# Seven-product q/k projection for later batches: placement of the combining additions relative to the deferred rope step

A Trainium2 kernel in Tile, reviewed for correctness before it was run.

## The reference

~~~python
import numpy as np
import jax
import jax.numpy as jnp
def _softmax(x, axis=-1):
    return jax.nn.softmax(x, axis=axis)
def _gelu(x):
    return jax.nn.gelu(x, approximate=True)
def _silu(x):
    return jax.nn.silu(x)
def _sigmoid(x):
    return jax.nn.sigmoid(x)
def _layernorm(x, axis=-1, eps=1e-05):
    m = jnp.mean(x, axis=axis, keepdims=True)
    v = jnp.var(x, axis=axis, keepdims=True)
    return (x - m) / jnp.sqrt(v + eps)
def _scatter_add(tgt, idx, src, axis=0):
    return tgt.at[idx].add(src)
def _segment_sum(src, seg, n):
    return jax.ops.segment_sum(src, seg, n)
kernel_name = 'mk_recurrent_d1_jaxref_r4_19e06c'
def setup_inputs(seed: int=0):
    np.random.seed(seed)
    _w = jnp.asarray
    def _L0_attn_setup():
        import jax, jax.numpy as jnp
        import numpy as np
        EMBED_DIM = 256
        NUM_HEADS = 16
        CONTEXT = 250
        MAX_PERIOD = 10000.0
        HEAD_DIM = EMBED_DIM // NUM_HEADS
        def _apply_rope(q, k):
            B, H, T, D = q.shape
            ds = jnp.arange(D // 2, dtype=jnp.float32)
            freqs = jnp.exp(ds * (-np.log(MAX_PERIOD) * 2.0 / D))
            ts = jnp.arange(T, dtype=jnp.float32)
            ang = ts[:, None] * freqs[None, :]
            cos = jnp.cos(ang)
            sin = jnp.sin(ang)
            def rot(x):
                xr = x.reshape(B, H, T, D // 2, 2)
                xa, xb = (xr[..., 0], xr[..., 1])
                ya = xa * cos - xb * sin
                yb = xa * sin + xb * cos
                return jnp.stack([ya, yb], axis=-1).reshape(B, H, T, D)
            return (rot(q), rot(k))
        key = jax.random.key(seed)
        k1, k2, k3 = jax.random.split(key, 3)
        B, T = (2, 512)
        query = jax.random.normal(k1, (B, T, EMBED_DIM), jnp.float32)
        in_proj_w = jax.random.normal(k2, (3 * EMBED_DIM, EMBED_DIM), jnp.float32) * EMBED_DIM ** (-0.5)
        out_proj_w = jax.random.normal(k3, (EMBED_DIM, EMBED_DIM), jnp.float32) * EMBED_DIM ** (-0.5)
        return {'query': query, 'in_proj_w': in_proj_w, 'out_proj_w': out_proj_w}
    _L0_attn_in = _L0_attn_setup()
    def _L0_ffn_setup():
        import jax, jax.numpy as jnp
        import numpy as np
        import math
        D_IN = 256
        FEATURES = (1024, 1024, 256)
        BATCH, SEQ = (8, 512)
        def _conn_dense(kernel_bool, x):
            w = jnp.where(kernel_bool, jnp.float32(1.0), jnp.float32(-1.0))
            return x @ w
        key = jax.random.key(seed)
        kx, kk0, kk1, kk2 = jax.random.split(key, 4)
        x = jax.random.normal(kx, (BATCH, SEQ, D_IN), dtype=jnp.float32)
        k0 = jax.random.randint(kk0, (2 * D_IN, FEATURES[0]), 0, 2).astype(jnp.bool_)
        k1 = jax.random.randint(kk1, (FEATURES[0], FEATURES[1]), 0, 2).astype(jnp.bool_)
        k2 = jax.random.randint(kk2, (FEATURES[1], FEATURES[2]), 0, 2).astype(jnp.bool_)
        s0 = jnp.asarray(1.0 / math.sqrt(2 * D_IN), dtype=jnp.float32)
        s1 = jnp.asarray(1.0 / math.sqrt(FEATURES[0]), dtype=jnp.float32)
        s2 = jnp.asarray(1.0 / math.sqrt(FEATURES[1]), dtype=jnp.float32)
        return {'x': x, 'k0': k0, 'k1': k1, 'k2': k2, 's0': s0, 's1': s1, 's2': s2}
    _L0_ffn_in = _L0_ffn_setup()
    _d = {'L0_attn_query': _L0_attn_in['query'], 'L0_attn_in_proj_w': _L0_attn_in['in_proj_w'], 'L0_attn_out_proj_w': _L0_attn_in['out_proj_w'], 'L0_ffn_k0': _L0_ffn_in['k0'], 'L0_ffn_k1': _L0_ffn_in['k1'], 'L0_ffn_k2': _L0_ffn_in['k2'], 'L0_ffn_s0': _L0_ffn_in['s0'], 'L0_ffn_s1': _L0_ffn_in['s1'], 'L0_ffn_s2': _L0_ffn_in['s2']}
    _x0 = _d['L0_attn_query']
    _d['L0_attn_query'] = jax.random.normal(jax.random.fold_in(jax.random.key(seed), 1), (8, 512, 256), dtype=_x0.dtype)
    del _x0
    return _d
def reference(L0_attn_query, L0_attn_in_proj_w, L0_attn_out_proj_w, L0_ffn_k0, L0_ffn_k1, L0_ffn_k2, L0_ffn_s0, L0_ffn_s1, L0_ffn_s2):
    def _L0_attn_ref(query, in_proj_w, out_proj_w):
        import jax, jax.numpy as jnp
        import numpy as np
        EMBED_DIM = 256
        NUM_HEADS = 16
        CONTEXT = 250
        MAX_PERIOD = 10000.0
        HEAD_DIM = EMBED_DIM // NUM_HEADS
        def _apply_rope(q, k):
            B, H, T, D = q.shape
            ds = jnp.arange(D // 2, dtype=jnp.float32)
            freqs = jnp.exp(ds * (-np.log(MAX_PERIOD) * 2.0 / D))
            ts = jnp.arange(T, dtype=jnp.float32)
            ang = ts[:, None] * freqs[None, :]
            cos = jnp.cos(ang)
            sin = jnp.sin(ang)
            def rot(x):
                xr = x.reshape(B, H, T, D // 2, 2)
                xa, xb = (xr[..., 0], xr[..., 1])
                ya = xa * cos - xb * sin
                yb = xa * sin + xb * cos
                return jnp.stack([ya, yb], axis=-1).reshape(B, H, T, D)
            return (rot(q), rot(k))
        B, T, E = query.shape
        H, D = (NUM_HEADS, HEAD_DIM)
        proj = query @ in_proj_w.T
        qkv = proj.reshape(B, T, 3, H, D)
        q = jnp.transpose(qkv[:, :, 0], (0, 2, 1, 3))
        k = jnp.transpose(qkv[:, :, 1], (0, 2, 1, 3))
        v = jnp.transpose(qkv[:, :, 2], (0, 2, 1, 3))
        q, k = _apply_rope(q, k)
        pos = jnp.arange(T)
        delta = pos[:, None] - pos[None, :]
        mask = (delta >= 0) & (delta < CONTEXT)
        scores = jnp.einsum('bhtd,bhsd->bhts', q, k) * D ** (-0.5)
        scores = jnp.where(mask[None, None, :, :], scores, jnp.finfo(scores.dtype).min)
        attn = jax.nn.softmax(scores, axis=-1)
        x = jnp.einsum('bhts,bhsd->bhtd', attn, v)
        x = jnp.transpose(x, (0, 2, 1, 3)).reshape(B, T, E)
        return x @ out_proj_w.T
    def _L0_ffn_ref(x, k0, k1, k2, s0, s1, s2):
        import jax, jax.numpy as jnp
        import numpy as np
        import math
        D_IN = 256
        FEATURES = (1024, 1024, 256)
        BATCH, SEQ = (8, 512)
        def _conn_dense(kernel_bool, x):
            w = jnp.where(kernel_bool, jnp.float32(1.0), jnp.float32(-1.0))
            return x @ w
        h = jnp.concatenate([x, -x], axis=-1)
        h = s0 * _conn_dense(k0, h)
        h = jax.nn.relu(h) * 2
        h = s1 * _conn_dense(k1, h)
        h = jax.nn.relu(h) * 2
        h = s2 * _conn_dense(k2, h)
        return h
    x = L0_attn_query
    xn = _layernorm(x, axis=-1)
    s = _L0_attn_ref(xn, L0_attn_in_proj_w, L0_attn_out_proj_w)
    g = _silu(_L0_ffn_ref(xn, L0_ffn_k0, L0_ffn_k1, L0_ffn_k2, L0_ffn_s0, L0_ffn_s1, L0_ffn_s2))
    x = x + s * g
    return x
~~~

## The kernel before

This version deadlocked:

~~~text
DeadlockException: Deadlock detected!
Tile u_q_2_1424 (needed by I-1427, InstTensorCopy from kernel.py::358) is waiting for a slot of tag 'u' of pool 'outs' (bufs=1); all of that tag's slots are held by u_k_2_1393.
If the tiles on a line above must be live at the same time, raise bufs= for their tag or give some of them another tag.
  line 1068, in kernel: with tile.TileContext(nc) as tc:
~~~

Parts that the change does not touch are left out, as marked.

~~~python
import heapq
import itertools
from contextlib import ExitStack
import concourse.bass as bass
import concourse.tile as tile
from concourse import mybir
from concourse.bass import ds, ts
from concourse.masks import make_identity
from concourse._compat import with_exitstack
F32 = mybir.dt.float32
F32R = mybir.dt.float32r
F16 = mybir.dt.float16
U8 = mybir.dt.uint8
AF = mybir.ActivationFunctionType
ALU = mybir.AluOpType
HEADS = 16
CONTEXT = 250
MAX_PERIOD = 10000.0
EPS = 1e-5
MASKED = -1e30
LEAST, MOST = 1e-20, 1e30
LEAST_VAR = 1e-7
X_SCALE = 2.0 ** -5
# ... lines 24 to 37 left out
):
    nc = tc.nc
    P = 128
    B, T, E = x.shape
    H = HEADS
    D = E // H
    NT = T // P
    EC = E // P
    F0, F1 = k0.shape[1], k1.shape[1]
    NF0, NF1 = F0 // P, F1 // P
    SEEN = (CONTEXT + P) // 2 * 2
    WIN = 3 * P
    NG = H // 4
    assert CONTEXT <= 2 * P and D == 16 and EC == 2 and NT == 4 and NG == 4
    const = ctx.enter_context(tc.tile_pool(name="const", bufs=1))
    xpool = ctx.enter_context(tc.tile_pool(name="xpool", bufs=1))
    one = ctx.enter_context(tc.tile_pool(name="one", bufs=1))
    stacks = ctx.enter_context(tc.tile_pool(name="stacks", bufs=2))
    turned = ctx.enter_context(tc.tile_pool(name="turned", bufs=1))
    work = ctx.enter_context(tc.tile_pool(name="work", bufs=2))
    small = ctx.enter_context(tc.tile_pool(name="small", bufs=4))
    hpool = ctx.enter_context(tc.tile_pool(name="hpool", bufs=1))
    probs = ctx.enter_context(tc.tile_pool(name="probs", bufs=7))
    dram = ctx.enter_context(tc.tile_pool(name="dram", bufs=2, space=bass.MemoryType.DRAM))
    PSUM = bass.MemoryType.PSUM
    ps_o = ctx.enter_context(tc.tile_pool(name="ps_o", bufs=1, space=PSUM))
    ps_b = ctx.enter_context(tc.tile_pool(name="ps_b", bufs=7, space=PSUM))
    def bank(name):
        return ps_b.tile([P, T], F32, tag="b", name=name)
    xs = {}
    def load_x(b, t):
        xs[b, t] = xpool.tile([P, E], F32, tag=f"x{t}", name=f"x_{b}_{t}")
# ... lines 70 to 72 left out
    raw_pool = raw.enter_context(tc.tile_pool(name="raw", bufs=1))
    s_sb = const.tile([P, 5], F32, name="s_sb")
    first_half, second_half = s_sb[:, 3:4], s_sb[:, 4:5]
    wqkv_sb = const.tile([P, EC, 3 * E], F32, name="wqkv_sb")
    wo_sb = const.tile([P, EC, E], F32, name="wo_sb")
    rope_sb = const.tile([P, 2, T], F32, name="rope_sb")
    kb0 = raw_pool.tile([P, 2 * EC, F0], U8, name="kb0")
    kb1 = raw_pool.tile([P, NF0, F1], U8, name="kb1")
    kb2 = raw_pool.tile([P, NF1, E], U8, name="kb2")
# ... lines 82 to 93 left out
    ident = const.tile([P, P], F32, name="ident")
    make_identity(nc, ident)
    ones = const.tile([P, NT], F32, name="ones")
    nc.gpsimd.memset(ones, 1.0)
    minus_half = const.tile([P, NT], F32, name="minus_half")
    nc.gpsimd.memset(minus_half, -0.5)
    v_pad = const.tile([P, NT, H // 2, 3, D], F32, name="v_pad")
    nc.gpsimd.memset(v_pad, 1.0)
    counts = const.tile([P, 3 * B], F32, name="counts")
    moments = const.tile([P, 2, 32], F32, name="moments")
    nc.gpsimd.memset(moments, 0.0)
    w0, w1, w2 = (
        const.tile(shape, F32R, name=f"w{i}_sb")
# ... lines 107 to 112 left out
    w_sums = const.tile([P, 4, 2, P], F32, name="w_sums")
    def of_w(c, half):
        return wqkv_sb[:, c, : 2 * E].rearrange("p (w a f) -> p w a f", w=2, a=2)[:, :, half]
    def sum_weights():
        s1, s2, s3, s4 = (w_sums[:, i] for i in range(4))
        sub = lambda out, a, b: nc.gpsimd.tensor_tensor(out, a, b, ALU.subtract)
        nc.gpsimd.tensor_tensor(s1, of_w(0, 1), of_w(1, 1), ALU.add)
        sub(s2, s1, of_w(0, 0))
        sub(s3, of_w(0, 0), of_w(0, 1))
        sub(s4, of_w(1, 0), s2)
    rows = const.tile([P, T], F32, name="rows")
    nc.vector.memset(rows, 1.0)
    sgn = const.tile([P, 3], F32, name="sgn")
    sgnx = const.tile([P, 1], F32, name="sgnx")
    sgn2 = const.tile([P, 3], F32, name="sgn2")
    sgnn = const.tile([P, 3], F32, name="sgnn")
    scales = const.tile([P, 2], F32, name="scales")
# ... lines 130 to 136 left out
    kd0 = raw_pool.tile([P, EC, F0], F16, name="kd0")
# ... lines 138 to 141 left out
    def make_w1(f, engine):
# ... lines 143 to 145 left out
        else:
            engine.tensor_scalar(w, k, sgn2[:, 1:2], sgnn[:, 1:2], ALU.mult, ALU.add)
    def make_w2():
        nc.gpsimd.tensor_scalar(w2, kb2, 4.0, -2.0, ALU.mult, ALU.add)
        mag = small.tile([P, 3], F32, tag="mag", name="mag")
        nc.vector.tensor_tensor(mag, s_sb[:, 0:3], sgn, ALU.mult)
# ... lines 152 to 157 left out
    SEQ = 42.0
# ... lines 159 to 161 left out
    def warm(count_):
        pw = ps_o.tile([P, P], F32, tag="po", name="warm")
# ... lines 164 to 167 left out
        def follow(at, more):
            for delay, f in more if isinstance(more, list) else ():
                heapq.heappush(due, (at + delay, next(count_), f))
        for _, cost, f in sorted(pieces, key=lambda piece: piece[0]):
            while due and due[0][0] <= clock:
                at, _, g = heapq.heappop(due)
                follow(at, g())
            more = f()
            clock += cost
            follow(clock, more)
        while due:
            at, _, g = heapq.heappop(due)
            follow(at, g())
    def stats(b):
        st = states[b] = {}
        n = 2 if b == 0 else NT
        mv = st["mv"] = moments[:, b % 2, : 3 * NT].rearrange("p (i t) -> p t i", t=NT)
        for t in range(NT):
            bn = small.tile([P, 6], F32, tag="bn", name=f"bn_{b}_{t}")
            nc.vector.bn_stats(bn, xs[b, t])
            nc.vector.bn_aggr(mv[:, t, 1:3], bn)
            if (t + 1) % n == 0:
                part = mv[:, t + 1 - n : t + 1, 0]
                nc.vector.tensor_scalar(part, mv[:, t + 1 - n : t + 1, 2], EPS, None, ALU.add)
                nc.gpsimd.tensor_tensor(part, part, minus_half[:, :n], ALU.pow)
        if b > 0:
            enough(b)
    def enough(b):
        mv = states[b]["mv"]
        nc.vector.scalar_tensor_tensor(
            mv[:, :, 2], mv[:, :, 2], LEAST_VAR, ones, ALU.is_ge, ALU.mult,
            accum_out=counts[:, 2 * B + b : 2 * B + b + 1],
        )
    raw_xT = {}
    def load_xT(b):
        raw_xT[b] = one.tile([P, EC, T], F32, tag="xT", name=f"xT_{b}")
        nc.sync.dma_start(raw_xT[b], x_t[b].rearrange("(c p) t -> p c t", p=P))
    def lay_down(b):
        turned_ = small.tile([P, 32], F32, tag="turned", name=f"moments_{b}")
        nc.vector.transpose(turned_, moments[:, b % 2])
        d = states[b]["moments"] = dram.tile([2 * NT, P], F32, tag="moments", name=f"d_{b}")
        for q in range(P // 32):
            nc.sync.dma_start(d[:, ts(q, 32)], turned_[32 * q : 32 * q + 2 * NT, :])
    def lay_over(b):
        st = states[b]
        of_all = st["of_all"] = turned.tile(
            [P, 2, T], F32, tag="mb", name=f"of_all_{b}", bufs=2
        )
        d = st["moments"].rearrange("(i t) p -> i (t p)", i=2)
        nc.sync.dma_start(of_all, d.partition_broadcast(P))
    def norm_turned(b, c):
        st = states[b]
        if c == 0:
            st["xT"] = raw_xT.pop(b)
            for p, dt in (("h", F16), ("l", F32R)):
                st["x" + p] = one.tile([P, EC, T], dt, tag="x" + p, name=f"x{p}_{b}")
        xT = st["xT"][:, c]
        for i, op in ((1, ALU.subtract), (0, ALU.mult)):
            nc.vector.tensor_tensor(xT, xT, st["of_all"][:, i], op)
        hi, lo = (st["x" + p][:, c] for p in "hl")
        if b > 1:
            sum_x(b, c)
        def low():
            nc.vector.scalar_tensor_tensor(lo, xT, sgnx, hi, ALU.mult, ALU.subtract)
        return [(3.2, lambda: nc.scalar.mul(hi, xT, sgnx)), (3.8, low)]
    def sum_x(b, c):
        st = states[b]
        if c == 0:
            st["x sums"] = turned.tile([P, 4, T // 2], F32, tag="hi", name=f"xs_{b}")
        t1, t2, t3, t4 = (st["x sums"][:, i] for i in range(4))
        x11, x12 = (st["xT"][:, 0, ts(k, T // 2)] for k in range(2))
        x21, x22 = (st["xT"][:, 1, ts(k, T // 2)] for k in range(2))
        sub = lambda out, a, b: nc.gpsimd.tensor_tensor(out, a, b, ALU.subtract)
        if c == 0:
            sub(t1, x12, x11)
        else:
            sub(t2, x22, t1)
            sub(t4, x21, t2)
            sub(t3, x22, x12)
    def norm(b, t):
        mv, xn = states[b]["mv"], xs[b, t]
        nc.vector.tensor_scalar(
            xn, xn, mv[:, t, 1:2], mv[:, t, 0:1], ALU.subtract, ALU.mult
        )
    def turn_x(b, t, plain=False):
        st = states[b]
        xn = xs.pop((b, t))
        if t == 0:
            st["xT"] = one.tile([P, EC, T], F32, tag="xT", name=f"xT_{b}")
            if plain:
                st["xp"] = one.tile([P, EC, T], F32, tag="xl", name=f"xp_{b}")
            else:
                for p, dt in (("h", F16), ("l", F32R)):
                    st["x" + p] = one.tile([P, EC, T], dt, tag="x" + p, name=f"x{p}_{b}")
        pt = bank(f"xnT_ps_{b}_{t}")[:, : EC * P].rearrange("p (c q) -> p c q", c=EC)
        for c in range(EC):
            nc.tensor.transpose(pt[:, c, :], xn[:, ts(c, P)], ident)
        if plain:
            nc.vector.tensor_copy(st["xT"][:, :, ts(t, P)], pt)
            nc.scalar.mul(st["xp"][:, :, ts(t, P)], pt, sgnx)
            return
        hi, lo = (st["x" + p][:, :, ts(t, P)] for p in "hl")
        nc.scalar.copy(st["xT"][:, :, ts(t, P)], pt)
        st["parts", t] = [
            lambda: nc.scalar.mul(hi, pt, sgnx),
            lambda: nc.vector.scalar_tensor_tensor(lo, pt, sgnx, hi, ALU.mult, ALU.subtract),
        ]
        if t + 1 == NT:
            first_parts(0, 1)
    def first_parts(*tiles):
        for t in tiles:
            for f in states[0].pop(("parts", t)):
                f()
    def project_v(b, t):
        st = states[b]
        v = bank(f"v_ps_{b}_{t}")[:, :E].rearrange("p (n s d) -> p n s d", s=2, d=D)
        for c in range(EC):
            nc.tensor.matmul(
                v.rearrange("p n s d -> p (n s d)"),
                st["xT"][:, c, ts(t, P)],
                wqkv_sb[:, c, 2 * E :],
                start=(c == 0),
                stop=(c == EC - 1),
            )
        return [(0.0, lambda: nc.scalar.copy(v_pad[:, t, :, 0:3:2, :], v))]
    def project(b, what, part, half=None):
        st = states[b]
        col = E * "qk".index(what) + P * "ab".index(part)
        if half == 1:
            ps = st.pop(part)
        else:
            ps = st[part] = bank(f"{what}{part}_ps_{b}")
        for cols in [slice(0, T)] if half is None else [ts(half, T // 2)]:
            for c in range(EC):
                nc.tensor.matmul(
                    ps[:, cols], wqkv_sb[:, c, ds(col, P)], st["xT"][:, c, cols],
                    start=(c == 0), stop=(c == EC - 1),
                )
        if half == 0:
            return
        m = turned.tile(
            [P, 2, T], F32, tag=f"m{part}", name=f"m_{what}{part}_{b}",
            bufs=2,
        )
        st[what, part] = m
        hi_after, lo_after = (4.0, 5.1) if b else (5.0, 6.2) if what == "k" else (4.6, 5.4)
        both_done = [
            (1.4, lambda: rotate(b, what)),
            (hi_after, lambda: split_hi(b, what)),
            (lo_after, lambda: split_lo(b, what)),
        ]
        def times(i):
            nc.vector.tensor_tensor(
                m[:, i], ps, rope_sb[:, i if part == "a" else 1 - i], ALU.mult
            )
        def both():
            times(0)
            times(1)
            if part == "b":
                return both_done
        return [(1.5 if b == 0 and what + part == "qb" else 0.0, both)]
    def project_seven(b, what, phase):
        st = states[b]
        H2 = T // 2
        n = "kq".index(what)
        w = "qk".index(what)
        s1, s2, s3, s4 = (w_sums[:, i, w] for i in range(4))
        w11, w12, w22 = (of_w(c, half)[:, w] for c, half in ((0, 0), (1, 0), (1, 1)))
        t1, t2, t3, t4 = (st["x sums"][:, i] for i in range(4))
        x11, x21, x22 = (
            st["xT"][:, c, ts(half, H2)] for c, half in ((0, 0), (1, 0), (1, 1))
        )
        def products(which, start):
            for bank_, half, a, b_ in which:
                nc.tensor.matmul(
                    st["seven"][bank_][:, ts(half, H2)], a, b_,
                    start=start and half == 0, stop=True, skip_group_check=True,
                )
        if phase == 0:
            st["seven"] = [bank(f"{what}{i}_ps_{b}") for i in range(2)]
            products(((0, 0, w11, x11), (0, 1, s2, t2), (1, 0, s3, t3), (1, 1, s1, t1)), True)
            u = st["u"] = outs.tile([P, H2], F32, tag="u", name=f"u_{what}_{b}")
            first, second = st["seven"]
            for part in "ab":
                st[what, part] = turned.tile(
                    [P, 2, T], F32, tag=f"m{part}", name=f"m_{what}{part}_{b}", bufs=2
                )
            y = st[what, "b"][:, 1, H2:]
            def sums():
                for out, ps in ((u, first), (y, second)):
                    nc.scalar.copy(out, ps[:, :H2])
                    nc.vector.tensor_tensor(out, out, ps[:, H2:], ALU.add)
            return [(0.0, sums)]
        products(((0, 0, w12, x21), (1, 0, w22, t4), (1, 1, s4, x22)), False)
        first, second = st["seven"]
        u, m, o = st["u"], st[what, "a"], st[what, "b"]
        def quarters():
            nc.scalar.copy(m[:, 1, :H2], first[:, :H2])
            nc.vector.tensor_tensor(m[:, 1, H2:], second[:, H2:], u, ALU.add)
            nc.vector.tensor_tensor(o[:, 1, :H2], second[:, :H2], u, ALU.add)
            return [(0.3 if n else 2.0, times)]
        def times():
            nc.vector.tensor_tensor(o[:, 1, H2:], o[:, 1, H2:], u, ALU.add)
            for t, order in ((m, (0, 1)), (o, (1, 0))):
                for i, r in enumerate(order):
                    nc.vector.tensor_tensor(t[:, i], t[:, 1], rope_sb[:, r], ALU.mult)
            hi_after = 6.0 if n else 5.3
            return [
                (1.4, lambda: rotate(b, what)),
                (hi_after, lambda: split_hi(b, what)),
                (hi_after + 1.1, lambda: split_lo(b, what)),
            ]
        return [(0.0, quarters)]
    def rotate(b, what):
        st = states[b]
        m, n = st[what, "a"], st.pop((what, "b"))
        for i, op in enumerate((ALU.subtract, ALU.add)):
            nc.gpsimd.tensor_tensor(m[:, i], m[:, i], n[:, i], op)
    def to_dram(b, what, part, tile_):
        st = states[b]
        if part == 0:
            st["dram", what] = dram.tile([P, 8, T], F32, tag=what, name=f"d{what}_{b}")
        for turn in range(2):
            place = 2 * turn + (part ^ (turn if what == "q" else 0))
            nc.sync.dma_start(
                st["dram", what][:, ds(2 * place, 2), :], tile_.bitcast(F32)
            )
    def split_hi(b, what):
        st = states[b]
        hi = st["hi"] = turned.tile([P, 2, T], F32R, tag="hi", name=f"{what}h_{b}")
        nc.scalar.copy(hi, st[what, "a"])
        to_dram(b, what, 0, hi)
    def split_lo(b, what):
        st = states[b]
        m = st.pop((what, "a"))
        lo = m.bitcast(F32R)
        nc.vector.tensor_tensor(lo, m, st["hi"].bitcast(F32), ALU.subtract)
        to_dram(b, what, 1, lo)
    def stack(b, g):
        st = states[b]
        for pair in range(2):
            for what in "kq":
                t = stacks.tile([P, T], F32R, tag=f"{what}{pair}", name=f"{what}_{b}_{g}_{pair}")
                rows = st["dram", what][ds(32 * g + 16 * pair, 16)]
                nc.sync.dma_start(t.bitcast(F32), rows.rearrange("p n t -> (p n) t"))
                st[what, g, pair] = t
    def prepare(b, plain=False):
        if b == 0 or plain:
            at = dict(stats=-40, norm=-38, x=-36, k=0, q=3, v=9.2)
            dp, dv = 1.5, 1.5
        else:
            at = dict(load=9, stats=9, down=10.5, over=12, norm=18.4, k=23.0, q=26.0, v=SEQ + 0.6)
            if b == 1:
                at.update(load=17.15, stats=14, down=16.9, over=17.2, norm=24.8, k=28.1, q=31.6)
            dp, dv = (0.01 if b == 1 else 1.5), 0.85
            at = {n: SEQ * (b - 1) + f for n, f in at.items()}
        out = [(at["stats"], 0, lambda: stats(b))]
        if "over" in at:
            out += [
                (at["load"], 0, lambda: load_xT(b)), (at["down"], 0, lambda: lay_down(b)),
                (at["over"], 0, lambda: lay_over(b)),
                (at["norm"], 0, lambda: norm_turned(b, 0)),
                (at["norm"] + 1.2, 0, lambda: norm_turned(b, 1)),
            ]
        for t in range(NT):
            if "over" not in at:
                out += [
                    (at["norm"] + t, 0, lambda t=t: norm(b, t)),
                    (at["x"] + t, 0.25, lambda t=t: turn_x(b, t, plain)),
                ]
            out.append((at["v"] + dv * t, 0.87, lambda t=t: project_v(b, t)))
        if b > 1 and not plain:
            for (what, phase), at_ in zip(
                itertools.product("kq", range(2)), (23.0, 24.7, 24.71, 26.4)
            ):
                out.append((
                    SEQ * (b - 1) + at_, 1.29 if phase else 1.72,
                    lambda w=what, i=phase: project_seven(b, w, i),
                ))
            return out
        for what in "kq":
            for n, part in enumerate("ab"):
                if b == 0 and what == "k" and not plain:
                    out += [
                        (-34.3 if n == 0 else -32.95, 0.87, lambda p=part: project(b, "k", p, 0)),
                        (at["k"] + dp * n, 0.87, lambda p=part: project(b, "k", p, 1)),
                    ]
                else:
                    out.append((
                        at[what] + dp * n, 1.75, lambda w=what, p=part: project(b, w, p),
                    ))
        return out
    def layer(b, name, src, w, f, part=0, parts_=1, cols=slice(0, T)):
        st = states[b]
        nc_in = w.shape[1]
        if f == 0 and part == 0 and cols.start == 0:
            for p, dt in (("h", F16), ("l", F32R)):
                st[name + p] = hpool.tile(
                    [P, NF0, T], dt, tag=f"{name}{p}", name=f"{name}{p}_{b}"
                )
        if part == 0:
            st["h"] = bank(f"h_ps_{b}_{f}")
        ph = st["h"][:, cols]
        of_both = [(p, c) for p in "hl" for c in range(nc_in)]
        n = len(of_both)
        for k in range(n * part // parts_, n * (part + 1) // parts_):
            p, c = of_both[k]
            nc.tensor.matmul(
                ph, weights(w, p, c, ts(f, P)), st[src + p][:, c, cols],
                start=(k == 0), stop=(k == n - 1),
            )
        if part + 1 < parts_:
            return
        hi, lo = (st[name + p][:, f, cols] for p in "hl")
        def low():
            nc.vector.scalar_tensor_tensor(lo, ph, 0.0, hi, ALU.max, ALU.subtract)
        high = lambda: nc.scalar.activation(hi, ph, AF.Relu)
        return [(0.0, high), (0.6 if f + 1 < NF0 else 0.0, low)]
    def outputs(b):
        n = 1 if b + 1 < B else 2
        return [(f, ts(half, T // n)) for half in range(n) for f in range(EC)]
    def beside(b, u, tag):
        st = states[b]
        if b + 1 == B and u % 2:
            return st[tag][:, T // 2 :]
        if b + 1 == B and u == 2 and tag == "xr":
            st[tag] = turned.tile([P, 2, T], F32, tag="mb", name=f"xr_{b}_{u}", bufs=2)[:, 0]
        else:
            pool = outs if tag == "den" else work
            st[tag] = pool.tile([P, T], F32, tag=tag, name=f"{tag}_{b}_{u}", bufs=1)
        return st[tag][:, : T // 2] if b + 1 == B else st[tag]
    def residual(b, u):
        f, cols = outputs(b)[u]
        xr = states[b]["xr", u] = beside(b, u, "xr")
        nc.sync.dma_start(xr, x_t[b, ts(f, P), cols])
    def last(b, u, how):
        st = states[b]
        f, cols = outputs(b)[u]
        pz = bank(f"z_ps_{b}_{u}")
        if b + 1 == B:
            pz = pz[:, : T // 2]
        if how == "at once":
            for c in range(NF1):
                nc.tensor.matmul(
                    pz, w2[:, c, ts(f, P)].bitcast(F32), st["h2p"][:, c, cols],
                    start=(c == 0), stop=(c == NF1 - 1),
                )
        else:
            for p in "hl":
                for c in range(NF1):
                    nc.tensor.matmul(
                        pz, weights(w2, p, c, ts(f, P)), st["h2" + p][:, c, cols],
                        start=(c == 0 and p == "h"), stop=(c == NF1 - 1 and p == "l"),
                    )
        if cols.start == 0:
            st["gate of", f] = outs.tile([P, T], F32, tag=f"gate{f}", name=f"gate_{b}_{f}")
        gate = st["gate", u] = st["gate of", f][:, cols]
        if how == "final":
            residual(b, u)
            den = beside(b, u, "den")
            halves = [ts(k, T // 4) for k in range(2)]
            def ends():
                if u == 2:
                    for k in halves:
                        nc.scalar.activation(
                            den[:, k], pz[:, k], AF.Exp, scale=scales[:, 1:2]
                        )
                    return [(0.1, ready)]
                nc.scalar.activation(den, pz, AF.Exp, scale=scales[:, 1:2])
                nc.scalar.activation(den, den, AF.Identity, bias=1.0)
                return [(0.88, ready)]
            def ready():
                if u == 2:
                    for k in halves:
                        nc.vector.tensor_scalar(den[:, k], den[:, k], 1.0, None, ALU.add)
                        nc.vector.reciprocal(den[:, k], den[:, k])
                else:
                    nc.vector.reciprocal(den, den)
                nc.vector.scalar_tensor_tensor(
                    gate, pz, scales[:, 0:1], den, ALU.mult, ALU.mult
                )
            return [(0.0, ends)]
        def scale():
            nc.vector.tensor_scalar(gate, pz, scales[:, 0:1], None, ALU.mult)
            if how != "later":
                at = 7.5 if u == 0 else 11.0
                return [(at, lambda: residual(b, u)), (at, lambda: gate_ready(b, u))]
        return [(0.0, scale)]
    def plain_ffn(b):
        st = states[b]
        for name, src, w in (("h1p", "xp", w0), ("h2p", "h1p", w1)):
            h = st[name] = hpool.tile(
                [P, NF0, T], F32, tag=name[:2] + "l", name=f"{name}_{b}"
            )
            n = w.shape[1]
            for f in range(NF0):
                ps = bank(f"f_h_{b}_{f}")
                for c in range(n):
                    nc.tensor.matmul(
                        ps, w[:, c, ts(f, P)].bitcast(F32), st[src][:, c, :],
                        start=(c == 0), stop=(c == n - 1),
                    )
                nc.scalar.activation(h[:, f], ps, AF.Relu)
# ... lines 571 to 582 left out
    HALF = NF1 * L2 / 2 + 2 * L3
# ... lines 584 to 591 left out
    def finish_ffn(b, u, how):
        quick.add(last_at(b, u))
        out = [(last_at(b, u), L3 * (2 if b + 1 < B else 1), lambda: last(b, u, how))]
        if how == "later":
# ... lines 596 to 600 left out
    def ffn(b):
        now = SEQ * b + (NT * L3 if b == 0 else 0)
        out = []
        for f in range(NF0):
            quick.add(now)
            out.append((now, L1, lambda f=f: layer(b, "h1", "x", w0, f)))
            now += L1
            if f % 4 == 3 and b > 0:
                now += 2 * L3
        if b + 1 == B:
            for half in range(2):
                cols = ts(half, T // 2)
                for f in range(NF1):
                    quick.add(now)
                    out.append((
                        now, L2 / 2,
# ... lines 617 to 621 left out
        for f in range(NF1):
            quick.add(now)
            inner.add(now + L2 / 2)
            for i in range(2):
                out.append(
# ... lines 627 to 635 left out
    HALF_BANK = T // 2
# ... lines 637 to 678 left out
    def exponentials(b, i, sc):
        tiles = [
            probs.tile([P, 2, T], F32, tag="p", name=f"p_{b}_{i}_{k}") for k in range(3)
# ... lines 682 to 725 left out
    def values(b, i, tiles):
# ... lines 727 to 735 left out
        if now[0][1:3] == (0, 0):
            st["po"] = ps_o.tile([P, T], F32, tag="po", name=f"po_{b}_{g}")
# ... lines 738 to 752 left out
    def keep(b, g, po):
        st = states[b]
        odd = g % 2
        S = st["S", g] = outs.tile([P, T], F32, tag="S", name=f"S_{b}_{g}", bufs=2)
        if odd:
            V = st["V", g // 2]
            nc.vector.scalar_tensor_tensor(V, po, second_half, V, ALU.mult, ALU.add)
            nc.vector.tensor_copy(S, po)
        else:
            V = st["V", g // 2] = outs.tile(
# ... lines 763 to 809 left out
    NC = 8 * T // P
# ... lines 811 to 814 left out
    def gather(b, pair):
        st = states[b]
        d = st["sums", pair] = dram.tile([8, T], F32, tag="sums", name=f"dsums_{b}_{pair}")
# ... lines 818 to 821 left out
    def pack(b, pair):
        st = states[b]
        sums = small.tile([P, NC], F32, tag="sums", name=f"sums_{b}_{pair}")
# ... lines 825 to 827 left out
    def invert(b, pair):
# ... lines 829 to 831 left out
        d = st["inverse", pair] = dram.tile([8, T], F32, tag="inverse", name=f"inv_{b}_{pair}")
        nc.sync.dma_start(d.rearrange("h (c t) -> (h c) t", t=NC), sums)
        above = small.tile([P, NC], F32, tag="above", name=f"above_{b}_{pair}")
# ... lines 835 to 843 left out
    def divide(b, pair):
        st = states[b]
        V = st["V", pair]
        R = turned.tile([P, 2, T], F32, tag="hi", name=f"R_{b}_{pair}")[:, 0]
        nc.vector.stream_shuffle(R, rows, [D * (n // D) for n in range(32)])
        return [(0.5, lambda: nc.gpsimd.tensor_tensor(V, V, R, ALU.mult))]
    def project_o(b, u, final=False):
# ... lines 851 to 861 left out
        if final and u in (1, 2):
            if u == 1:
                st["att"] = turned.tile([P, 2, T], F32, tag="ma", name=f"att_{b}", bufs=2)
            att = st["att"][:, u - 1, : T // 2]
            def out_of_psum():
# ... lines 867 to 869 left out
                adder = nc.vector if u == 1 else nc.gpsimd
                adder.tensor_tensor(y, y, xr, ALU.add)
                nc.sync.dma_start(out_t[b, ts(f, P), cols], y)
            return [(0.0, out_of_psum)]
# ... lines 874 to 877 left out
        def store():
            y = st.pop(("gate", u))
            very_last = final and u + 1 == len(outputs(b))
            adder, queue = (nc.vector, nc.scalar) if very_last else (nc.gpsimd, nc.sync)
            adder.tensor_tensor(y, y, xr, ALU.add)
            queue.dma_start(out_t[b, ts(f, P), cols], y)
        return [(0.0, product)]
# ... lines 885 to 908 left out
    whole = small.tile([1, 1], mybir.dt.int32, tag="whole", name="whole")
    def add_up():
        total = bank("total")[0:1, : 3 * B]
        nc.tensor.matmul(total, ones[:, 0:1], counts, start=True, stop=True)
        found_f = small.tile([1, 1], F32, tag="found", name="found_f")
        nc.vector.tensor_reduce(found_f, total, mybir.AxisListType.X, ALU.add)
        nc.vector.tensor_copy(whole, found_f)
    def hint():
# ... lines 917 to 920 left out
    def swap():
        nonlocal outs
        raw.close()
        outs = ctx.enter_context(tc.tile_pool(name="outs", bufs=1))
# ... lines 925 to 954 left out
    ET = mybir.EngineType
# ... lines 956 to 959 left out
    def shifted(b, g, t, r, po):
# ... lines 961 to 973 left out
        p, turned_ = (
            probs.tile([P, 2, T], F32, tag="p", name=f"f_p{k}_{b}_{t}_{h}") for k in range(2)
# ... lines 976 to 987 left out
        top = small.tile([P, 1], F32, tag="top", name=f"f_top_{b}_{t}_{h}")
# ... lines 989 to 1003 left out
    with tc.If(found < n_rows, label="general"):
        for b in range(B):
# ... lines 1006 to 1011 left out
            for g in range(NG):
                stack(b, g)
                po = ps_o.tile([P, T], F32, tag="po", name=f"f_po_{b}_{g}")
# ... lines 1015 to 1021 left out
def _rope(t, d):
# ... lines 1023 to 1027 left out
    return np.tile(both, (1, HEADS, 1)).astype(np.float32)
def kernel(**inputs):
# ... lines 1030 to 1034 left out
    B, T, E = x.shape
    D = E // HEADS
# ... lines 1037 to 1040 left out
    s = np.tile(np.array(scales + [0, 0], np.float32), (128, 1))
# ... lines 1042 to 1058 left out
    for name, a in laid_out.items():
        a = np.ascontiguousarray(a)
        arrays[f"in_{name}_dram"] = a
        args.append(
            nc.dram_tensor(
# ... lines 1064 to 1066 left out
    args.append(nc.dram_tensor("out_dram", (B, E, T), F32, kind="ExternalOutput").ap())
# ... lines 1068 to 1072 left out
~~~

## The change

For batches after the second, the q and k projections use seven half-size block products instead of eight, with products kept as running sums in two PSUM banks and a shared term `u` held in a one-slot SBUF tile. The change puts all additions that read `u` together in `quarters`, which runs straight after the second phase's matmuls. `times`, which is deferred so that it does not crowd the vector engine, keeps only the rope multiplications. The tile `u` of k is then finished with before the `u` of q is first written.

~~~diff
--- before.py
+++ after.py
@@ -364,11 +364,11 @@
         def quarters():
             nc.scalar.copy(m[:, 1, :H2], first[:, :H2])
             nc.vector.tensor_tensor(m[:, 1, H2:], second[:, H2:], u, ALU.add)
             nc.vector.tensor_tensor(o[:, 1, :H2], second[:, :H2], u, ALU.add)
+            nc.vector.tensor_tensor(o[:, 1, H2:], o[:, 1, H2:], u, ALU.add)
             return [(0.3 if n else 2.0, times)]
         def times():
-            nc.vector.tensor_tensor(o[:, 1, H2:], o[:, 1, H2:], u, ALU.add)
             for t, order in ((m, (0, 1)), (o, (1, 0))):
                 for i, r in enumerate(order):
                     nc.vector.tensor_tensor(t[:, i], t[:, 1], rope_sb[:, r], ALU.mult)
             hi_after = 6.0 if n else 5.3
~~~

## The check

The check is the build for the chip, then a run in the instruction-level simulator with its race detector on. The run must end, and the outputs must be finite and agree with the reference within bounds. The ways it can end:

A. it passes
B. a data race: two accesses to the same memory (SBUF, PSUM or DRAM) that nothing orders, a PSUM bank conflict among them
C. a semaphore race: a wait that different increments can meet, or an increment or clear that is not ordered with a wait and can change what the wait sees
D. deadlock or hang: instructions wait on each other for ever, whether the build finds the cycle, the simulator stops, or the run times out
E. NaN or inf turns up in an output or on the way
F. wrong values: finite, but they differ from the reference by more than the check allows
G. a read of memory that was never written or still holds another tile's data, or an access out of bounds
H. the build refuses the kernel: no space, an operand or instruction that the hardware rules do not allow, or a check of the builder such as low-precision accumulation
I. the chip stops the program with an error

## The review, before the run

**Slot of `u` (pool `outs`, bufs=1).** The piece runner advances `clock` by each cost and runs due callbacks before the next piece.
- Let k phase 1 end at clock C. Its `return [(0.0, quarters)]` is due at exactly C, so `quarters` of k runs before the body of q phase 0.
- Phase 0 of q costs 1.72, so `sums` of q, which first writes `u_q`, is due at C+1.72.
- `times` of k is due at C+2.0. Before the change it held the last read of `u_k`, after `u_q`'s first write and behind the vector add in `sums` of q. That is the reported cycle.
- Now `u_k` is touched only in `sums` and `quarters` of k. Both precede q phase 0 in program order.
- `u_q` ends in `quarters` of q, long before batch b+1, so one slot suffices for every b from 2 to 7.

**Closures.** Phase 1 of k binds `u, m, o` and `first, second` when it runs, before q phase 0 replaces `st["u"]` and `st["seven"]`. Safe.

**Order inside the moved code.** `o[:, 1, H2:]` was filled in `sums` through `y`. The moved add completes it, and nothing reads it until `times`. The add stays on the vector engine and has the same operands, so values do not change. The loop in `times` writes `t[:, 0]` from `t[:, 1]` and then scales `t[:, 1]` in place.

**Arithmetic of the seven products**, which the earlier build never reached. Write Aij for output half i and input chunk j.
- The code has s1=A21+A22, s2=s1−A11, s3=A11−A21, s4=A12−s2. It also has t1=x12−x11, t2=x22−t1, t3=x22−x12, t4=x21−t2.
- Phase 0 gives `u` = A11x11+s2t2 and `y` = s3t3+s1t1.
- Phase 1 adds A12x21 to the first bank, and A22t4 and s4x22 to the second.
- The quarters are C11 = `first[:, :H2]`, C12 = `second[:, H2:]`+u, C21 = `second[:, :H2]`+u and C22 = y+u. All four agree with Winograd's form, the reversed sign of t4 included.
- Rope orders (0,1) and (1,0) match `project`.

**PSUM.** `start=start and half == 0` clears a bank's written-bits once. The other half then finds them clear and overwrites, and phase 1 accumulates. This is the shared-bank idiom of the Trainium skill, "PSUM — Partial Sum Buffer". Phase 1 must follow the reads in `sums`; these are accesses to the same tile, so Tile orders them. Every vector add has at most one PSUM input, and GpSimd sees only SBUF.

**Tag `mb`, bufs=2.** The order is of_all, m_kb, m_qb. The reads of `of_all` end in `norm_turned` (18.4 and 19.6), before m_qb is written. Tag `ma` holds only m_ka and m_qa here.

**Tag `hi`, bufs=1, the least trusted place.** It carries `x sums`, then the high parts of k and q, and the `R` of `divide`.
- `x sums` ends with q phase 1, roughly C+4.7.
- The k high part starts at C+2.0+5.3 = C+7.3 and its `split_lo` is at C+8.4.
- The q high part starts no earlier than C+1.72+1.29+0.3+6.0 = C+9.3. These three do not overlap.
- The times of `divide` are not shown. An `R` first written between a `split_hi` and its `split_lo` would block the vector engine.
- The change does not move these callbacks. The earlier report names only `u`, which clears what comes before it in batch 2 but not what comes after.

**Uninitialised reads.** All of `u`, `m[:, 1]` and `o[:, 1]` is written before `times`. The call of `sum_weights` is not shown; it must precede batch 2.

**Numerics.** All of this is fp32 with one level of recombination, so the added rounding should be small.

Chances: A 0.80, B 0.01, C 0.01, D 0.11, E 0.01, F 0.03, G 0.01, H 0.02, I 0.00.

Forecast: A

## The result

The version passed the check.

## Why

The two versions differ in the place of one add, so the pair of runs decides the main point. With `nc.vector.tensor_tensor(o[:, 1, H2:], o[:, 1, H2:], u, ALU.add)` in `times`, the build reported a deadlock over tag `u`. With that line in `quarters`, the check passed.

**Slot of `u`.** Let C be the clock at the end of k's phase 1.
- Code order before the change: `sums` of k writes `u_k`, `quarters` of k reads it at C, and `sums` of q first writes `u_q` at C+1.72. `times` of k then reads `u_k` for the last time at C+2.0.
- The first write of `u_q` (the waiter) thus stood in the code ahead of the last read of `u_k` (the holder). `u_q` waited for the only slot, and `u_k` could not give it up before that read.
- The read sat on the vector engine, behind the vector add in `sums` of q, which needs `u_q`. The report names the tile, the tag and the holder. The queue part of the chain is inferred from the code.
- Now `return [(0.0, quarters)]` is due at C. The line `while due and due[0][0] <= clock:` runs it before q's phase 0, so every read of `u_k` precedes the first write of `u_q`.

Leaving any read of `u` in `times` would restore the old order. Two other changes that should remove this cycle are a second slot for `u`, if the pool has the space, or a k delay below 1.72 in place of 2.0. Neither was run.

**Values.** The moved add completes C22 from `y`, which `sums` wrote. Nothing between `quarters` and `times` touches that quarter, and the first rope product that reads `o[:, 1]` comes later. A rope product placed ahead of the add would have used y without u (not run).

**PSUM sums.** `start=start and half == 0` gives one clearing matmul per bank. With `start=start` alone, the second half's matmul would clear the bits of the first half. Phase 1 would then overwrite A11x11 with A12x21 and s3t3 with A22t4, leaving C11 and C21 wrong (not run). If the general branch did not overwrite the outputs, the passing values show that the sums survive from phase 0 to phase 1 in the simulator.

**Closures.** `u, m, o` and `first, second` are bound when k's phase 1 runs, before q replaces `st["u"]` and `st["seven"]`. A lookup of `st["u"]` inside `times` would have found q's tile (not run).

**Tag `hi`.** `x sums`, the high parts and `R` share one slot. By the delays, k's high part lives from C+7.3 to C+8.4, and q's starts no earlier than C+9.3. The place of `R` is in lines left out. The pass shows that the built order finds no cycle there.

**Not settled.** The pass does not show how much room the schedule has against a change of delays. It does not show whether the branch `tc.If(found < n_rows, label="general")` was entered. Nor does it separate the rounding of the seven products from the rest of the error.

## On a chip

Nothing shown ran on a chip. The shared-bank accumulation rests on the written-bit rules that the Trainium skill, "PSUM — Partial Sum Buffer", reports as measured on trn2: one clearing matmul per bank, then disjoint columns. The output of `project_seven` covers all 128 partitions, so the per-quadrant form of those bits does not disturb it; real engine timing and the rounding of fp32 matmuls on silicon remain open.

## The review in hindsight

The forecast was right. The deciding step was placing three events on one clock: `quarters` of k at C, `sums` of q at C+1.72 and `times` of k at C+2.0. That explains the reported holder and waiter, and shows that moving the one add takes away the last late read of `u_k`.

The algebra check was also worth its space. The version before stopped in the build, so the seven products of that version had no run behind them.

One statement was firmer than its evidence. The review wrote "behind the vector add in `sums` of q. That is the reported cycle." The report names the waiting tile and its instruction, the tag, the pool and the holder, but not what the holder waits for, so the queue link is a deduction.

The pass over tags was not complete. For `mb` the review listed of_all, m_kb and m_qb, but `beside` also takes an `mb` tile for `xr` in the last batch. For `ma`, `project_o` takes an `att` tile when `final` is set. Neither caused trouble.

The doubt over `R` in tag `hi` was fairly left open, since its times are in lines left out.

## What to carry to other kernels

When a tag has one slot, list the last access of each tile and the first write of the next in the order in which the code issues them, deferred callbacks included. Here the next tile's first write came at the end of the next piece (cost 1.72), so a read put off by 2.0 fell behind it. Moving that read ahead of the write can cure the deadlock without another buffer. When an earlier build stopped in a deadlock, check the arithmetic behind it afresh, because that build gave no run to test it.
